# A change to a kernel

A Trainium2 kernel in raw Bass. Each change is traced through the code before it is run; then its result is given, and at the end why.

## The kernel

This version passes the check below. Parts that the changes do not touch are left out, as marked.

~~~python
from contextlib import ExitStack
from dataclasses import dataclass
from typing import Callable
import numpy as np
import concourse.bass as bass
from concourse import mybir
ALU = mybir.AluOpType
ACT = mybir.ActivationFunctionType
AX = mybir.AxisListType
F32 = mybir.dt.float32
F32R = mybir.dt.float32r
BF16 = mybir.dt.bfloat16
I32 = mybir.dt.int32
B, S, D = 32, 128, 128
H, HD = 16, 8
G = 2
NG = B // G
GT = G * S
# ... lines 19 to 21 left out
PARTS = 3
WINDOWS = ((0, PARTS), (1, PARTS), (2, PARTS))
ROWS = sum(hi - lo for lo, hi in WINDOWS) * HD
HALVES = 2
HH = H // HALVES
BASE = 64
# ... lines 28 to 31 left out
class At:
    STEPS = G * RING
    def __init__(self, reg, k):
        self.reg, self.k = reg, k
# ... lines 36 to 49 left out
    def has(self, lo, hi):
        return self.reg is not None or lo <= self.k <= hi
# ... lines 52 to 58 left out
class Semaphores:
    def __init__(self, nc):
        self.nc, self.made, self.kept = nc, [], []
# ... lines 62 to 75 left out
    def clear(self):
        with self.nc.Block() as block:
            @block.gpsimd
            def _(pool):
# ... lines 80 to 82 left out
class Stage:
    def __init__(self, semaphores, name):
        self.semaphores, self.name = semaphores, name
    def __call__(self, label):
        self.semaphores.made.append(self.semaphores.nc.alloc_semaphore(f"{self.name}_{label}"))
        return self.semaphores.made[-1]
    def keep(self, label):
        self.semaphores.kept.append(self.semaphores.nc.alloc_semaphore(f"{self.name}_{label}"))
# ... lines 91 to 98 left out
                emit(At(i, k))
        k = loop_to
    for k in range(k, last + 1):
        emit(At(None, k))
def joined_steps(engine, lead, lead_emit, emit, first, loops, last, handed=None, ask=0):
    def lead_step(t):
        if handed is not None and t.reg is None and t.k == lead.join - ask:
            engine.wait_ge(handed, 1)
        lead_emit(t)
    if lead is None:
        steps(engine, emit, first, loops, last)
        return
    steps(engine, lead_step, lead.begun, lead.loops, lead.join - 1)
    offset = lead.join - first
    for k in range(lead.join, lead.last + 1):
        lead_step(At(None, k))
        emit(At(None, k - offset))
    steps(engine, emit, lead.last + 1 - offset, loops, last)
@dataclass
class Program:
    sp: Callable
    pool: Callable
    dve: Callable
    act: Callable
    pe: Callable
class Ahead:
    def __init__(self):
        self.lead = None
    def steps(self):
        return range(self.lead.first, self.lead.begun)
# ... lines 129 to 141 stand in the diff
        return self.sources(self.splits[self.LATE:])
# ... lines 143 to 149 stand in the diff
            engine.dma_start(staging, source).then_inc(loaded, 16)
    def spread_bias(self, engine, by_rel_stored):
        source, by_rel_dram, _ = self.by_rel
        copies = KVH * S // D
        engine.dma_start(by_rel_dram.ap().rearrange("h (p i) r -> (h p) i r", i=copies), source[:].unsqueeze(1).to_broadcast([D, copies, RELS])).then_inc(by_rel_stored, 16)
    def load_bias(self, sp, by_rel_stored, bias_loaded):
        _, by_rel_dram, bias = self.by_rel
        sp.wait_ge(by_rel_stored, 16)
        for h in range(KVH):
            sp.dma_start(bias[:, h % 2, h // 2, :], bass.AP(by_rel_dram, h * S * RELS + S - 1, [[RELS - 1, S], [1, S]])).then_inc(bias_loaded, 16)
        sp.wait_ge(bias_loaded, 16 * KVH)
    def take_hi(self, nc, act, i, early_loaded, late_loaded, hi_made):
        if i == 0:
            act.wait_ge(early_loaded, 16 * len(self.early()))
        if i == self.n_early():
            act.wait_ge(late_loaded, 16 * len(self.late()))
        whole, hi, _ = self.split_pieces()[i]
        nc.scalar.copy(hi, whole).then_inc(hi_made, 1)
    def take_lo(self, nc, pool, i, hi_made, lo_made):
        whole, hi, lo = self.split_pieces()[i]
        pool.wait_ge(hi_made, i + 1)
        nc.gpsimd.tensor_tensor(lo, whole, hi.bitcast(F32), ALU.subtract).then_inc(lo_made, 1)
    def fold(self, nc, pool, i, folds_loaded, fold_step):
        staging, _, halves, total, factor = self.folds[i]
        if i == 0:
            pool.wait_ge(folds_loaded, 16 * len(self.sources(self.folds)))
        else:
            pool.wait_ge(fold_step, 3 * i)
        nc.gpsimd.tensor_tensor(halves[:], staging[:, 0:2], staging[:, 2:4], ALU.add).then_inc(fold_step, 1)
        pool.wait_ge(fold_step, 3 * i + 1)
# ... lines 180 to 182 left out
class Norm:
    SLOTS = 8
    def __init__(self, nc, ctx):
        def sb(label, shape):
            return ctx.enter_context(nc.sbuf_tensor(label, shape, F32))
        self.stats = sb("norm_stats", [S, self.SLOTS, 6])
        self.moments = sb("norm_moments", [S, self.SLOTS, 2])
        self.var_eps = sb("norm_var_eps", [S, self.SLOTS])
        self.eps = sb("norm_eps", [S, self.SLOTS])
        self.minus_half = sb("norm_minus_half", [S, self.SLOTS])
        self.one = sb("norm_one", [S, self.SLOTS])
        self.mean = sb("norm_mean", [S, B])
        self.rstd = sb("norm_rstd", [S, B])
# ... lines 196 to 218 left out
class Opening:
    PIECES = (0, 4, 8, 16, 24, 32)
    def __init__(self, nc, sem, ctx, a, x_sb, norm, ident, identb, by_rel):
        def sb(label, shape, dt=F32):
            return ctx.enter_context(nc.sbuf_tensor(f"load_{label}", shape, dt))
        self.a, self.x_sb, self.norm, self.ident, self.identb, self.by_rel = a, x_sb, norm, ident, identb, by_rel
        self.table = sb("table", [BUCKETS, REP, D])
        self.table_halves = sb("table_halves", [BUCKETS, 2, D])
        self.table_mean = sb("table_mean", [BUCKETS, D])
        self.buckets = sb("buckets", [BUCKETS, RELS])
        self.ones = sb("ones", [SHIFT, HH, GT], BF16)
        self.stats, self.moments, self.var_eps = sb("stats", [S, B, 6]), sb("moments", [S, B, 2]), sb("var_eps", [S, B])
        self.ident_step, self.stats_taken, self.moments_ready = sem("ident_step"), sem("stats_taken"), sem("moments_ready")
        self.var_ready, self.rstd_ready = sem("var_ready"), sem("rstd_ready")
        self.table_loaded, self.fold_step, self.rel_made, self.rel_ready = sem("table_loaded"), sem("fold_step"), sem("rel_made"), sem("rel_ready")
        self.ones_ready, self.ones_placed = sem("ones_ready"), sem("ones_placed")
        self.x_loaded = [sem(f"x_loaded{i}") for i in range(len(self.PIECES) - 1)]
    def batches(self, i):
        return range(self.PIECES[i], self.PIECES[i + 1])
    def piece_of(self, batch):
        return next(i for i in range(len(self.PIECES) - 1) if batch in self.batches(i))
# ... lines 240 to 246 left out
    def place_ones(self, engine, QK):
        engine.wait_ge(self.ones_ready, 1)
        for p in range(RING):
            for half in range(HALVES):
                at = half * BASE + ROWS
                engine.dma_start(QK[p][at:at + SHIFT, 1], self.ones[:]).then_inc(self.ones_placed, 16)
# ... lines 253 to 284 left out
    def keep_table(self, nc, act, ps_rel):
        act.wait_ge(self.rel_made, 1)
        nc.scalar.copy(self.by_rel[:], ps_rel).then_inc(self.rel_ready, 1)
def head_attention(nc, sem, name, x_sb, norm, ident, identb, QK, layers, mask, scale, prepare, opening, make_lead, staging, make_follow, handed):
    with ExitStack() as ctx:
        tiles = ExitStack()
        def sb(label, shape, dt=F32):
            return tiles.enter_context(nc.sbuf_tensor(f"{name}_{label}", shape, dt))
        def psum(label, shape, dt=F32):
            return tiles.enter_context(nc.psum_tensor(f"{name}_{label}", shape, dt))
# ... lines 295 to 301 left out
        NL = len(layers)
        NB_ALL, NG_ALL = NL * B, NL * NG
        kv_src = [source for _, source in layers]
        wq, wk, wv, wo = ([sb(f"w{c}{i}", [D, D]) for i in range(NL)] for c in "qkvo")
        bq, bk, bv = ([sb(f"b{c}{i}", [D, 1]) for i in range(NL)] for c in "qkv")
        bo = [sb(f"bo{i}", [S, D]) for i in range(NL)]
# ... lines 308 to 321 left out
        qk_dram = [nc.dram_tensor(f"{name}_qk_parts{p}", (2, PARTS, D, GT), BF16) for p in range(RING)]
# ... lines 323 to 335 left out
        loaded, qk_loaded = [sem(f"loaded{i}") for i in range(NL)], [sem(f"qk_loaded{i}") for i in range(NL)]
# ... lines 337 to 339 left out
        prep_early, prep_late, prep_folds = sem("prep_early"), sem("prep_late"), sem("prep_folds")
        prep_hi, prep_lo, prep_fold = sem("prep_hi"), sem("prep_lo"), sem("prep_fold")
# ... lines 342 to 346 left out
        q_made = sem("q_made")
        qk_made = sem("qk_made")
        qk_ready = sem("qk_ready")
        v_made = sem("v_made")
        v_ready = sem("v_ready")
        split_step = sem("split_step")
        qk_stored = [sem.keep(f"qk_stored{p}") for p in range(2)]
        qk_placed = [sem(f"qk_placed{p}") for p in range(RING)]
        max_scored = sem("max_scored")
        max_taken = sem("max_taken")
        shift_hi = sem("shift_hi")
        shiftT_made = sem("shiftT_made")
        shiftT_ready = sem("shiftT_ready")
        shift_placed = [sem(f"shift_placed{p}") for p in range(2)]
        exp_scored = sem("exp_scored")
        exp_done = sem("exp_done")
        pv_done = sem("pv_done")
        spread_ready = sem("spread_ready")
        spread_turned = sem("spread_turned")
        recip_ready = sem("recip_ready")
        o_ready = sem("o_ready")
        oT_made = sem("oT_made")
        oT_ready = sem("oT_ready")
        y_made = sem("y_made")
        x_biased = sem("x_biased")
        x_done = sem("x_done")
        stats_taken = sem("stats_taken")
        LOADS = 4 + 3 * masked
        N_SPLIT = 4 + masked
        SPLITS = N_SPLIT + 4
# ... lines 377 to 389 stand in the diff
            engine.wait_ge(x_done, NB_ALL)
        tiles.close()
        staging.close()
        follow = make_follow(ctx, normed, over, opening and opening.stats[:].rearrange("s b c -> s (b c)"))
        def slot(t, ahead=0):
            return (t.k // G + ahead) % RING
        def layer_of(t, group):
            return min((t.k // G + group) // NG, NL - 1)
        def layer_at(t, batch):
            return min((t.k + batch) // B, NL - 1)
        def kv_of(t, group):
            return xnT if kv_src[layer_of(t, group)] is None else kvT
        def rows_of(half, n):
            return slice(half * BASE, half * BASE + n)
        def heads_of(v):
            return slice(v * HU, (v + 1) * HU)
        def q_turn(t):
            first = t.reg is None and t.k // G == -FA
            return t.k % 2 == (1 if first and lead is not None else 0) and t.has(-2 * FA, 2 * NG_ALL - 2 - 2 * FA)
        def v_heads(tile):
            return tile[:, :, SLOT:SLOT + H * TILE].rearrange("s j (h d) -> s j h d", d=TILE)
        def load_qk_weights(engine, i):
            w = layers[i][0]
            for dst, src in ((wq, w["q"]), (wk, w["k"]), (bq, w["bq"]), (bk, w["bk"])):
                engine.dma_start(dst[i][:], src).then_inc(qk_loaded[i], 16)
        def load_vo_weights(engine, i):
            w = layers[i][0]
            for dst, src in ((wv, w["v"]), (wo, w["o"]), (bv, w["bv"]), (bo, w["bo"])):
                engine.dma_start(dst[i][:], src).then_inc(loaded[i], 16)
        def sp_program(sp):
            if kv_src[0] is not None:
                sp.dma_start(kvT[0][:], kv_src[0][:, 0:GT]).then_inc(kv_loaded[0], 16)
            if opening is not None:
                for i in range(len(Opening.PIECES) - 1):
                    opening.load_x(sp, i)
                opening.place_ones(sp, QK)
            for i in range(0 if opening is None else 1, NL):
# ... lines 427 to 434 left out
            if lead is not None:
                prepare.load(sp, 0, 1, prepare.early(), prep_early)
            follow.sp_start(sp)
            def emit(t):
                if t.has(-2 * LA, 2 * NG_ALL - 1 - 2 * LA):
                    p, half = slot(t, LA), t.k % 2
                    if half == 0:
                        if opening is not None and t.k == -2 * LA:
                            sp.wait_ge(opening.ones_placed, 16 * HALVES * RING)
                        sp.wait_ge(qk_stored[p % 2], t.pair(16, LA, 1))
                        apart(sp, t, turns_sp)
                        need(sp, exp_scored, t.batch(PAIRS))
                        apart(sp, t, turns_sp)
                    row = 0
                    for lo, hi in WINDOWS:
                        n = (hi - lo) * HD
                        source = bass.AP(qk_dram[p], half * HH * GT, [[H * GT, n], [(PARTS + lo) * D * GT, 2], [1, HH * GT]])
                        sp.dma_start(QK[p][half * BASE + row:half * BASE + row + n].rearrange("r c h t -> r c (h t)"), source).then_inc(qk_placed[p], 16)
                        row += n
                if t.has(1 - MA, NB_ALL - MA):
                    p, j = (t.k + MA - 1) // G % RING, (t.k + MA - 1) % G
                    turned = shiftT[(t.k + MA - 1) % 2]
                    sp.wait_ge(shiftT_ready, t.batch(1, MA))
                    apart(sp, t, turns_sp)
                    for i in range(SHIFT):
                        at = ROWS + i
                        sp.dma_start(QK[p][at:at + BASE + 1:BASE, 0, :, j * S:j * S + S], turned[:, i, :]).then_inc(shift_placed[(t.k + MA - 1) % 2], 16)
                to = layer_of(t, FA + 1)
                if kv_src[to] is not None and t.k % 2 == 0 and t.has(-2 * FA, 2 * NG_ALL - 4 - 2 * FA):
                    p = slot(t, FA + 1)
                    need(sp, v_made, t.group(1, FA + 2 - RING))
                    apart(sp, t, turns_sp)
                    need(sp, qk_made, t.group(1, FA + 2 - RING))
                    apart(sp, t, turns_sp)
# ... lines 469 to 475 stand in the diff
                if t.reg is None and 0 <= t.k - CLEAR < CLEARS and follow.sp_clear is not None:
                    follow.sp_clear(sp, t.k - CLEAR)
                if t.reg is None and t.k == NB_ALL - 2 and follow.sp_tables is not None:
                    follow.sp_tables(sp)
            steps(sp, emit, FIRST, LOOPS, LAST)
            follow.sp(sp)
        def pool_program(pool):
            pool.sem_inc(rstd_ready, norm.SLOTS // G)
            if opening is not None:
                opening.make_ident(nc, pool)
            for p in range(RING):
                nc.gpsimd.memset(V[p][:], 0.0).then_inc(v_zeroed, 1)
                if p == 1 and opening is not None:
                    opening.finish(nc, pool, 0)
            pool.wait_ge(v_zeroed, RING)
            for p in range(RING):
                nc.gpsimd.memset(v_heads(V[p])[:, :, :, HD:HD + 1], 1.0).then_inc(v_filled, 1)
            if opening is not None:
                opening.finish(nc, pool, 1)
                opening.finish(nc, pool, 2)
            def split(t):
                a = 0
                made = parts[slot(t, FA) % 2]
                need(pool, qk_stored[slot(t, FA) % 2], t.pair(16, FA))
                apart(pool, t, turns_pool)
                for c in range(2):
                    pool.wait_ge(qk_ready, t.group(2, FA * 2 + c + 1))
                    apart(pool, t, turns_pool)
                    full = qk_full[:, c, :]
                    hi, mid, lo = (made[:, c, r if c == 0 else PARTS - 1 - r] for r in range(PARTS))
# ... lines 506 to 509 left out
                        pool.wait_ge(split_step, t.group(SPLITS, FA * SPLITS + a))
                        apart(pool, t, turns_pool)
                    if masked and c == 0:
                        did(nc.gpsimd.tensor_tensor(qm[:].rearrange("f (j q) -> f j q", j=G), full.rearrange("f (j q) -> f j q", j=G),
                                                    any_all[:].unsqueeze(1).to_broadcast([D, G, S]), ALU.mult))
                        full = qm[:]
                    did(nc.gpsimd.tensor_scalar(hi, full, 1.0, 0.0, ALU.mult, ALU.add))
                    did(nc.gpsimd.tensor_tensor(rest[:], full, hi, ALU.subtract))
                    did(nc.gpsimd.tensor_scalar(mid, rest[:], 1.0, 0.0, ALU.mult, ALU.add))
                    did(nc.gpsimd.tensor_tensor(lo, rest[:], mid, ALU.subtract))
                p = slot(t, FA)
                need(pool, qk_placed[p], t.turn(96, 0, 2 * FA))
                apart(pool, t, turns_pool)
                pool.dma_start(qk_dram[p].ap().rearrange("c r f t -> f (c r) t"), made[:].rearrange("f c r t -> f (c r) t")).then_inc(qk_stored[p % 2], 16)
            def emit(t):
                even = t.k % 2 == 0
                if masked and t.reg is None and t.k == FIRST:
                    pool.wait_ge(mask_step, 8)
                if not even and t.has(1 - 2 * FA, 2 * NG_ALL - 1 - 2 * FA):
                    split(t)
                    of = layer_of(t, FA)
                    if t.k == 2 * (of * NG - FA) + 1:
                        pool.wait_ge(loaded[of], 16 * LOADS)
                    pool.wait_ge(xn_ready, t.group(1, FA + 1))
                    xg = x_sb[:, bass.ds(t.group(G, (FA - of * NG) * G), G), :]
                    nc.gpsimd.tensor_tensor(xg, xg, bo[of][:].unsqueeze(1).to_broadcast([S, G, D]), ALU.add).then_inc(x_biased, 1)
                if opening is not None and t.reg is None and t.k in OPEN_POOL:
                    opening.finish(nc, pool, OPEN_POOL[t.k])
                if even and t.has(4, NB_ALL + 2):
                    pool.wait_ge(moments_ready, t.group(1, -1))
# ... lines 540 to 550 stand in the diff
                if t.reg is None:
                    for j in FRONTS.get(t.k, ()):
                        follow.pool_front(pool, Turn(None, j))
            joined_steps(pool, lead, lead and lead.pool, emit, FIRST, LOOPS, LAST)
            follow.pool(pool)
        def dve_program(dve):
            if opening is not None:
                norm.constants(nc)
                nc.vector.memset(opening.ones[:], 1.0).then_inc(opening.ones_ready, 1)
                opening.take_stats(nc, dve, 0)
                opening.take_stats(nc, dve, 1)
            def read_masks():
                nc.vector.memset(ones[:], 1.0).then_inc(mask_step, 1)
                dve.wait_ge(loaded[0], 16 * LOADS)
                nc.vector.tensor_scalar(keep[:], mask_in[:], 0.0, None, ALU.not_equal).then_inc(mask_step, 1)
                dve.wait_ge(mask_step, 2)
                nc.vector.tensor_reduce(row_any[:], keep[:, 0, :], AX.X, ALU.max).then_inc(mask_step, 1)
            def make_drops():
                dve.wait_ge(mask_step, 4)
                nc.vector.tensor_scalar(any_all[:], ps_xv[:, 0, 0:S], 1.0, None, ALU.min).then_inc(mask_step, 1)
                dve.wait_ge(mask_step, 5)
                nc.vector.tensor_scalar(keep[:], keep[:], -1.0, 1e30, ALU.add, ALU.mult).then_inc(mask_step, 1)
                dve.wait_ge(mask_step, 6)
                nc.vector.tensor_scalar(drop_q[:], keep[:, 0, :], row_any[:, 0:1], None, ALU.mult).then_inc(mask_step, 1)
                nc.vector.tensor_tensor(drop_k[:], keep[:, 1, :], any_all[:], ALU.mult).then_inc(mask_step, 1)
                dve.wait_ge(mask_step, 8)
            def normalise(t):
                need(dve, xnT_made, t.group(1, FA + 1))
                if layer_of(t, FA + 1) > 0:
                    dve.wait_ge(rstd_ready, t.group(1, FA + 2 - NG + norm.SLOTS // G))
# ... lines 581 to 588 left out
            def maxima(t, v):
                if t.has(-MA, NB_ALL - MA - 1):
# ... lines 591 to 595 left out
            def emit(t):
# ... lines 597 to 600 left out
                if t.has(3, NB_ALL + 2):
# ... lines 602 to 604 left out
                if t.has(1 - MA, NB_ALL - MA):
# ... lines 606 to 610 left out
                if not odd and t.has(4, NB_ALL + 2):
# ... lines 612 to 619 left out
                if t.has(1, NB_ALL):
# ... lines 621 to 626 left out
                if t.has(2, NB_ALL + 1):
# ... lines 628 to 635 left out
                if t.reg is None:
                    for j in FRONTS.get(t.k, ()):
                        follow.dve_front(dve, Turn(None, j))
                    if t.k == NB_ALL - 1:
                        follow.dve_logits(dve)
                    if t.k == NB_ALL:
                        follow.dve_choose(dve)
                    if t.k == NB_ALL + 1:
# ... lines 644 to 650 left out
        def act_program(act):
# ... lines 652 to 659 left out
            def emit(t):
                now, nxt, prev = t.has(0, NB_ALL - 1), t.has(1 - MA, NB_ALL - MA), t.has(1, NB_ALL)
# ... lines 662 to 669 left out
                if t.has(2, NB_ALL + 1):
# ... lines 671 to 675 left out
                    nc.scalar.activation(oT[:], ps_out[:, 0, :], ACT.Identity, bias=bv[of][:, 0:1]).then_inc(oT_ready, 1)
# ... lines 677 to 680 left out
                if t.reg is None and t.k == NB_ALL:
                    follow.act_route(act)
                if front:
                    act.wait_ge(xnT_made, t.group(1, FA + 1))
                    need(act, qk_made, t.group(1, FA + 1 - RING))
                    need(act, v_made, t.group(1, FA + 1 - RING))
                    nc.scalar.copy(xnT[slot(t, FA)][:], ps_xv[:, 0, :]).then_inc(xnT_ready, 1)
                if now:
                    exponents(t, 1)
                if q_turn(t):
                    if t.k // G == layer_of(t, FA) * NG - FA:
                        act.wait_ge(qk_loaded[layer_of(t, FA)], 64)
                    act.wait_ge(q_made, t.group(1, FA + 1))
                    need(act, split_step, t.group(SPLITS, (FA - 1) * SPLITS + N_SPLIT))
                    nc.scalar.activation(qk_full[:, 0, :], ps_qk[:, 0, :], ACT.Identity, bias=bq[layer_of(t, FA)][:, 0:1]).then_inc(qk_ready, 1)
                if t.k % 2 == 1 and t.has(1 - 2 * FA, 2 * NG_ALL - 1 - 2 * FA):
                    act.wait_ge(qk_made, t.group(1, FA + 1))
                    need(act, split_step, t.group(SPLITS, FA * SPLITS))
                    nc.scalar.activation(qk_full[:, 1, :], ps_qk[:, 1, :], ACT.Identity, bias=bk[layer_of(t, FA)][:, 0:1]).then_inc(qk_ready, 1)
                if t.k % 2 == 1 and t.has(1 - 2 * VA, 2 * NG_ALL - 1 - 2 * VA):
                    if t.k == 1 - 2 * VA:
                        act.wait_ge(v_filled, RING)
                    act.wait_ge(v_made, t.group(1, VA + 1))
                    need(act, pv_done, t.group(PAIRS * G, 0))
                    nc.scalar.copy(v_heads(V[slot(t, VA)])[:, :, :, 0:HD], ps_xv[:, 1, :].rearrange("s (j h d) -> s j h d", j=G, d=HD)).then_inc(v_ready, 1)
                if lead is None and t.reg is None and BULK[0] <= t.k < BULK[1]:
                    prepare.load(act, t.k - BULK[0], BULK[1] - BULK[0], prepare.early(), prep_early)
                if opening is not None and t.reg is None and t.k == LAST - 8:
                    act.wait_ge(opening.rel_ready, 1)
                    prepare.spread_bias(act, by_rel_stored)
                if t.reg is None and WORK <= t.k < WORK + 16 and prepare.folds:
                    prepare.load(act, t.k - WORK, 16, prepare.sources(prepare.folds), prep_folds)
# ... lines 713 to 725 stand in the diff
                    for j in FRONTS.get(t.k, ()):
                        follow.act_front(act, Turn(None, j))
            joined_steps(act, lead, lead and lead.act, emit, FIRST, LOOPS, LAST, handed)
            follow.act(act)
        def pe_program(pe):
            if opening is not None:
                pe.wait_ge(opening.ident_step, 3)
            def count_masks():
                pe.wait_ge(mask_step, 3)
                nc.tensor.matmul(ps_xv[:, 0, 0:S], ones[:], keep[:, 1, :], start=True, stop=True).then_inc(mask_step, 1)
            def take_banks(t):
                if t.k == FIRST:
                    pe.wait_ge(lead.qk_ready, 2 * NG - 2)
                if t.k == 1 - 2 * FA:
                    pe.wait_ge(lead.qk_ready, 2 * NG)
                if t.k == -MA:
                    pe.wait_ge(lead.biased, B)
                if t.k == 0:
                    pe.wait_ge(lead.pT_ready, B)
                    pe.wait_ge(lead.v_ready, NG)
                    pe.wait_ge(lead.o_ready, B)
                if t.k == 1:
                    pe.wait_ge(lead.x_done, B)
            def scores(t, v):
                with_max, with_exp = t.has(-MA, NB_ALL - MA - 1), t.has(0, NB_ALL - 1)
                q_of, e_of = (t.k + MA) // G % RING, slot(t)
                max_of, exp_of = (slice(j * S, (j + 1) * S) for j in ((t.k + MA) % G, t.k % G))
                if with_max:
                    if v == 0:
                        pe.wait_ge(qk_placed[q_of], t.turn(96, 1, MA))
# ... lines 756 to 803 left out
            def project_q(t):
# ... lines 805 to 809 left out
                if t.has(1 - MA, NB_ALL - MA):
                    pe.wait_ge(shiftT_ready, t.batch(1, MA))
                nc.tensor.matmul(ps_qk[:, 0, :], wq[of][:], xnT[p][:], start=True, stop=True).then_inc(q_made, 1)
            def project_k(t):
# ... lines 814 to 817 left out
                if t.has(1 - MA, NB_ALL - MA):
# ... lines 819 to 849 left out
            def emit(t):
                even = t.k % 2 == 0
                now, nxt, prev = t.has(0, NB_ALL - 1), t.has(1 - MA, NB_ALL - MA), t.has(1, NB_ALL)
# ... lines 853 to 864 left out
                if t.has(2, NB_ALL + 1):
# ... lines 866 to 873 left out
                if t.has(2, NB_ALL + 1):
# ... lines 875 to 883 left out
                if t.reg is None:
                    if t.k == NB_ALL - 3:
                        pe.wait_ge(max_taken, PAIRS * NB_ALL)
# ... lines 887 to 896 left out
KVH, WD = 4, 64
FEAT = KVH * WD
REP = H // KVH
RELS = 2 * S
# ... lines 901 to 921 left out
def shared_heads(nc, sem, name, x_sb, norm, ident, folded, bias, ctx, bank_scores, bank_pT_v, bank_o, bank_xy, bank_k, bank_q):
    def sb(label, shape, dt=F32, side="left"):
        return ctx.enter_context(nc.sbuf_tensor(f"{name}_{label}", shape, dt, side=side))
# ... lines 925 to 970 left out
    def dve_step(t):
# ... lines 972 to 982 left out
        if t.has(-AHEAD, B - 1 - AHEAD):
# ... lines 984 to 986 left out
            nc.vector.tensor_tensor(scores[p][:], ps_scores[:, :, 0:2 * S].rearrange("q r (j k) -> q r j k", j=2), bias[:], ALU.add).then_inc(biased, 1)
# ... lines 988 to 1008 left out
    def act_step(t):
# ... lines 1010 to 1020 left out
        if t.has(-2, B - 3):
            act.wait_ge(max_ready, t.batch(1, 3))
            need(act, probs_ready, t.batch(1, 2))
            for s in range(KVH):
                last = nc.scalar.activation(E[:, s, :], scores[t.k % 2][:, s // 2, s % 2, :], ACT.Exp, bias=neg_max[t.k % 2][:, s:s + 1], accum_out=sums[:, s:s + 1])
# ... lines 1026 to 1120 left out
CHUNKS = (
    [(None, True)] * 2 + [(e, True) for e in range(EXP) for _ in range(2)],
# ... lines 1123 to 1156 left out
def experts(nc, sem, name, x_sb, norm, ident, QK, w, small, matrices, layer, out, ctx, normed, over):
# ... lines 1158 to 1161 left out
    n_up = sum(up for _, up in chunks)
# ... lines 1163 to 1166 left out
    def sb(label, shape, dt=F32, stack=ctx):
        return stack.enter_context(nc.sbuf_tensor(f"{name}_{label}", shape, dt))
# ... lines 1169 to 1196 left out
    def psum(label, shape):
        return ctx.enter_context(nc.psum_tensor(f"{name}_{label}", shape, F32))
# ... lines 1199 to 1243 left out
    def before(of, c):
        return sum(x <= c for x in of)
# ... lines 1246 to 1353 left out
    def route_find(dve, h, choice):
        these = half_of(h, B)
        source, top = (probs, others)[choice][:, these], best[:, choice, these]
        did(nc.vector.tensor_reduce(top, source, AX.X, ALU.max))
        did(nc.vector.tensor_tensor(hit[:, these], source, per_token(top), ALU.is_equal))
# ... lines 1359 to 1393 left out
    def dve_rest(dve):
# ... lines 1395 to 1434 left out
        def take_lo(t, c, group=0):
            if c in lo_by_dve:
                b = buffer(t, c, group)
                dve.wait_ge(hi_ready, t.batch(C, group * C + c + 1))
                need(dve, down_done, t.batch(C, group * C + c + 1 - HB))
                nc.vector.tensor_tensor(hidden_lo[b][:], hidden[b][:], hidden_hi[b][:].bitcast(F32), ALU.subtract).then_inc(lo_dve, 1)
        def emit(t):
            now, prev = t.has(0, NMG - 1), t.has(1, NMG)
            for c in range(C):
                if now:
                    make_hidden(t, c)
                if now and c > 0:
                    take_lo(t, c - 1)
                if prev and c == 0:
                    take_lo(t, C - 1, -1)
# ... lines 1450 to 1494 left out
    def act_rest(act):
# ... lines 1496 to 1502 left out
        def take_hi(t, c, group=0):
            b = buffer(t, c, group)
            act.wait_ge(hidden_ready, t.batch(C, group * C + c + 1))
            need(act, down_done, t.batch(C, group * C + c + 1 - HB))
            nc.scalar.copy(hidden_hi[b][:], hidden[b][:]).then_inc(hi_ready, 1)
# ... lines 1508 to 1513 left out
        def emit(t):
            now, prev = t.has(0, NMG - 1), t.has(1, NMG)
            for c in range(C):
                if now and not (t.reg is None and t.k == 0 and c < AHEAD):
                    squash(t, c)
                if now and c > 0:
                    take_hi(t, c - 1)
                if prev and c == 0:
                    take_hi(t, C - 1, -1)
# ... lines 1523 to 1551 left out
    def pe_rest(pe):
        over(pe)
        pe.sem_inc(y_turned, 1)
        def three(out, hi, lo, rhs_hi, rhs_lo, start, stop):
            nc.tensor.matmul(out, hi, rhs_hi, start=start, stop=False, skip_group_check=True)
            nc.tensor.matmul(out, lo, rhs_hi, start=False, stop=False, skip_group_check=True)
            return nc.tensor.matmul(out, hi, rhs_lo, start=False, stop=stop, skip_group_check=True)
# ... lines 1559 to 1624 left out
def sparse_experts(nc, sem, name, x_sb, norm, ident, QK, w, small, matrices, ctx, normed, over, blank, ahead):
    def sb(label, shape, dt=F32, stack=ctx):
        return stack.enter_context(nc.sbuf_tensor(f"{name}_{label}", shape, dt))
    def psum(label, shape):
        return ctx.enter_context(nc.psum_tensor(f"{name}_{label}", shape, F32))
# ... lines 1630 to 1641 left out
    before, ones = sb("before", [S, S], BF16), sb("ones", [S, S], BF16)
# ... lines 1643 to 1683 left out
    scattered = [[sem.keep(f"scattered{h}_{choice}") for choice in range(2)] for h in range(2)]
# ... lines 1685 to 1827 left out
    def route_find(dve, h, choice):
        these = half(h, B)
        source, top = (probs, others)[choice][:, these], best[:, choice, these]
        if choice == 0:
            dve.wait_ge(squashed, 2 * h + 2)
        did(nc.vector.tensor_reduce(top, source, AX.X, ALU.max))
        did(nc.vector.tensor_tensor(hit[:, these], source, per_token(top), ALU.is_equal))
# ... lines 1835 to 1887 left out
    def dve_rest(dve):
# ... lines 1889 to 1894 left out
        def take_lo(u):
            dve.wait_ge(hi_ready, u + 1)
            need(dve, last_done, u - 2)
            nc.vector.tensor_tensor(hT_lo[u % 3][:], ps_hT[:, u % 2, 0:F], hT_hi[u % 3][:].bitcast(F32), ALU.subtract).then_inc(lo_ready, 1)
# ... lines 1899 to 1919 left out
        for u in range(FIRST, LAST + 1):
# ... lines 1921 to 1924 left out
            if exists(u + TURN_H):
                take_lo(u + TURN_H)
# ... lines 1927 to 1977 left out
    def act_rest(act):
# ... lines 1979 to 1983 left out
        def take_hi(u):
            act.wait_ge(hT_made, u + 1)
            need(act, last_done, u - 2)
            nc.scalar.copy(hT_hi[u % 3][:], ps_hT[:, u % 2, 0:F]).then_inc(hi_ready, 1)
# ... lines 1988 to 1998 left out
        for u in range(FIRST, LAST + 1):
            if exists(u + LAG):
                squash(u + LAG)
            if exists(u + TURN_H):
                take_hi(u + TURN_H)
# ... lines 2004 to 2011 left out
            for front, at in enumerate(LEAD_FRONT):
                if u - at in (2, 4, 6):
                    ahead.lead.act_early(front, (u - at) // 2 - 1)
# ... lines 2015 to 2037 left out
    def pe_rest(pe):
# ... lines 2039 to 2065 left out
        def last_products(u):
# ... lines 2067 to 2071 left out
            for c in range(2):
                at = bass.ds(expert[u] * 2 + c, 1) if routed(u) else slice(c, c + 1)
                both = down[:, at].rearrange("f a p d -> f (a p d)")
# ... lines 2075 to 2095 left out
        for u in range(FIRST, LAST + 1):
# ... lines 2097 to 2111 left out
            for front, at in enumerate(LEAD_FRONT):
                if u - at in (1, 3, 5):
                    ahead.lead.pe_early(front, (u - at) // 2)
# ... lines 2115 to 2120 left out
def decoder(nc, a, out):
    scale = HD ** -0.5
    with ExitStack() as ctx:
        def sb(stack, label, shape, dt=F32):
            return stack.enter_context(nc.sbuf_tensor(label, shape, dt))
# ... lines 2126 to 2128 left out
        bias = sb(ctx, "bias", [S, 2, 2, S])
# ... lines 2130 to 2132 left out
        def heads(sem, name, layers, mask, prepare, opening, make_lead, staging, make_follow):
            names = ("q", "k", "v", "o", "bq", "bk", "bv", "bo")
            return head_attention(nc, sem, name, x_sb, norm, ident, identb, QK, [({c: a[f"{layer}_{c}"] for c in names}, kv) for layer, kv in layers],
                           mask, scale, prepare, opening, make_lead, staging, make_follow, None if make_lead is None else handed)
        def counts(layer):
            n = len(CHUNKS[layer])
            return {"gate": n, "up": sum(up for _, up in CHUNKS[layer]), "down": n}
        def matrices(stack, layer):
            if layer == 0:
                n = (EXP + 1) * 2
                return [*(sb(stack, f"experts0_gate_up_{part}", [128, 2 * n, 128], F32R) for part in ("hi", "lo")), sb(stack, "experts0_down", [128, n, 2, 128], F32R)]
            return [sb(stack, f"experts{layer}_{kind}_{part}", [128, n, 128], F32R)
                    for kind, n in counts(layer).items() for part in ("hi", "lo")]
        def splits(staging, layer, made):
            whole = [sb(staging, f"experts{layer}_whole{i}", [128, len(CHUNKS[layer]), 128]) for i in range(Prepare.LATE)]
            if layer == 0:
                gate_up_hi, gate_up_lo, down = made
                n = (EXP + 1) * 2
                first, second = slice(0, n), slice(n, 2 * n)
                return [(whole[0], a["experts0_gate_up"][:, first], gate_up_hi[:, first], gate_up_lo[:, first]),
                        (whole[1], a["experts0_gate_up"][:, second], gate_up_hi[:, second], gate_up_lo[:, second]),
                        (whole[0], a["experts0_down"], down[:, :, 0, :], down[:, :, 1, :])]
            return [(whole[i % Prepare.LATE][:, 0:n], a[f"experts{layer}_{kind}"], *made[2 * i:2 * i + 2])
                    for i, (kind, n) in enumerate(counts(layer).items())]
        def router_tiles(stack, layer):
            return [sb(stack, f"experts{layer}_{c}", [D, n]) for c, n in (("router", SLOTS), ("router_bias", SLOTS), ("rank", EXP))]
        def mixture(sem, layer, small, made):
            name = f"experts{layer}"
            def follow(stack, normed, over, blank):
                w = {c: a[f"{name}_{c}"] for c in ("router", "router_bias", "rank")}
                if layer == 0:
                    w["tables"] = a[f"{name}_tables"]
                    return sparse_experts(nc, sem, name, x_sb, norm, ident, QK, w, small, made, stack, normed, over, blank, ahead)
                return experts(nc, sem, name, x_sb, norm, ident, QK, w, small, made, layer, out, stack, normed, over)
            return follow
        with ExitStack() as shared:
            folded = [sb(shared, f"shared1_{c}", [D, FEAT]) for c in "qkvo"]
            with ExitStack() as first:
                made = matrices(first, 0)
                small = router_tiles(first, 0)
                with ExitStack() as staging:
                    by_rel = sb(staging, "by_rel", [D, RELS])
                    by_rel_dram = nc.dram_tensor("by_rel_dram", (KVH, S, RELS), F32)
                    to_split = splits(staging, 0, made)
                    halves = sb(staging, "halves", [D, 2, FEAT])
                    folds = [(sb(staging, f"shared1_{c}_whole", [D, REP, FEAT]), a[f"shared1_{c}"], halves, total, factor)
# ... lines 2179 to 2185 stand in the diff
                made = matrices(second, 1)
                small = router_tiles(second, 1)
                with ExitStack() as staging:
                    shared_sem = sems.stage("shared1")
                    def lead(stack, *banks):
                        ahead.lead = shared_heads(nc, shared_sem, "shared1", x_sb, norm, ident, folded, bias, stack, *banks)
                        first_sems.release()
                        return ahead.lead
                    late = heads(sems.stage("cross1"), "cross1", (("cross1", a["ctxT"]),), (a["mask"], a["maskT"]), Prepare(splits(staging, 1, made)), None,
                          lead, staging, mixture(sems.stage("experts1"), 1, small, made))
        with nc.Block() as block:
            @block.sync
            def _(sp):
                early.sp(sp)
                sp.sem_inc(finished, 1)
                sp.wait_ge(handed, 1)
                late.sp(sp)
            @block.gpsimd
            def _(pool):
                early.pool(pool)
                pool.wait_ge(finished, 4)
                for run in used:
                    pool.sem_clear(run)
                pool.sem_inc(handed, 1)
                late.pool(pool)
            @block.vector
            def _(dve):
                early.dve(dve)
                dve.sem_inc(finished, 1)
                late.dve(dve)
            @block.scalar
            def _(act):
# ... lines 2218 to 2221 left out
            def _(pe):
# ... lines 2223 to 2227 left out
def head_weights(name, wq, bq, wk, bk, wv, bv, wo, bo):
    each = H * HD // wk.shape[0]
    def heads(m):
        return np.repeat(m.reshape(-1, HD, *m.shape[1:]), each if m.shape[0] != H * HD else 1, axis=0)
# ... lines 2232 to 2234 left out
    def width_first(m):
        return np.swapaxes(heads(m), 0, 1).reshape(H * HD, *m.shape[1:])
# ... lines 2237 to 2242 left out
def layout(i):
# ... lines 2244 to 2252 left out
    def chunked(m):
        return np.moveaxis(m.reshape(m.shape[0], m.shape[1], -1, 128), 1, 0).reshape(m.shape[1], -1, 128)
    def chunked_down(m):
        return np.swapaxes(m.reshape(-1, 128, m.shape[-1]), 0, 1)
    def padded(*columns):
        m = np.zeros((columns[0].shape[0], SLOTS), np.float32)
        at = 0
        for c in columns:
            m[:, at:at + c.shape[1]] = c
            at += c.shape[1]
# ... lines 2263 to 2273 left out
    F = f["w1"].shape[2]
# ... lines 2275 to 2287 left out
    bucket = (np.abs(rel)[:, None] >= np.array(BOUNDS)).sum(1) + 16 * (rel > 0)
# ... lines 2289 to 2292 left out
def kernel(**inputs):
# ... lines 2294 to 2297 left out
    aps = {k[3:]: nc.dram_tensor(k, v.shape, mybir.dt.from_np(v.dtype), kind="ExternalInput").ap() for k, v in arrays.items()}
# ... lines 2299 to 2301 left out
~~~

## The check

Each version is built for the chip and then run in the instruction-level simulator with its race detector on. The run must end, and the outputs must be finite and agree with the reference within bounds. A version can fail by a data race, a semaphore race, a deadlock, NaN or inf, wrong values, a read of memory that it has not written, or a refusal by the build. The simulator fills memory that was never written with NaN and refuses most reads of bytes that still belong to an earlier tile. The race detector takes semaphore waits and drains, with what follows from them, as order. Queue order serves between TensorE's matmuls and transposes, except in the row-tile case below; on another engine it does not order a compute instruction's write after an earlier compute instruction's read, whatever the distance. It also counts as data races, when nothing orders them, two engines on one PSUM bank and 32-partition quadrant, reads included; two matmuls from different row tiles of one tiling mode into one bank and quadrant; and two Pool instructions in which different Q7 cores both read or both write the same 16 partitions, the cores being counted from each operand's start partition. A wait on an engine's compute instruction covers its earlier compute instructions. Most reads of SBUF or PSUM bytes last written under another tensor's name are refused, padding included.

## Change 1, to the kernel above

~~~diff
--- before.py
+++ after.py
@@ -129,13 +129,14 @@
 class Prepare:
     LATE = 2
     PIECES = 4
-    def __init__(self, splits=(), folds=(), by_rel=None):
-        self.splits, self.folds, self.by_rel = splits, folds, by_rel
-    def cuts(self, n):
-        at = [n * i // self.PIECES for i in range(self.PIECES + 1)]
+    def __init__(self, splits=(), folds=(), by_rel=None, shares=1):
+        self.splits, self.folds, self.by_rel, self.shares = splits, folds, by_rel, shares
+    def cuts(self, n, shares=1):
+        pieces = self.PIECES * shares
+        at = [n * i // pieces for i in range(pieces + 1)]
         return [slice(lo, hi) for lo, hi in zip(at, at[1:]) if hi > lo]
     def split_pieces(self):
-        return [(whole[:, cut], hi[:, cut], lo[:, cut]) for whole, source, hi, lo in self.splits for cut in self.cuts(source.shape[1])]
+        return [(whole[:, cut], hi[:, cut], lo[:, cut]) for whole, source, hi, lo in self.splits for cut in self.cuts(source.shape[1], self.shares)]
     def early(self):
         return self.sources(self.splits[:self.LATE])
     def late(self):
@@ -143,7 +144,7 @@
     def sources(self, found):
         return [(staging[:, cut], source[:, cut]) for staging, source, *_ in found for cut in self.cuts(source.shape[1])]
     def n_early(self):
-        return sum(len(self.cuts(source.shape[1])) for _, source, *_ in self.splits[:self.LATE])
+        return sum(len(self.cuts(source.shape[1], self.shares)) for _, source, *_ in self.splits[:self.LATE])
     def load(self, engine, step, of_steps, pieces, loaded):
         each = -(-len(pieces) // of_steps)
         for staging, source in pieces[step * each:(step + 1) * each]:
@@ -377,13 +378,13 @@
         FIRST, LAST = -2 * FA - 1, NB_ALL + 2
         LOOPS = [(i * B + 4, i * B + (20 if NL > 1 else 12)) for i in range(NL)]
         WORK, BULK = LOOPS[0][1], (-4, 4)
-        EACH = 2 if NL > 1 else 1
         LATE_LOAD = [WORK + 9 + 2 * i for i in range(4)] if NL > 1 else [WORK + 6, WORK + 7]
-        LATE_SPLIT, FOLDS = (NB_ALL - 11, NB_ALL - 7) if NL > 1 else (WORK + 10, NB_ALL - 12)
+        LATE_SPLIT, FOLDS = (NB_ALL - 12, NB_ALL - 7) if NL > 1 else (WORK + 10, NB_ALL - 12)
         CLEAR = NB_ALL - CLEARS + 1
         FRONTS = {NB_ALL - 4: (-1,), NB_ALL - 3: (0, 1), NB_ALL - 2: (2, 3), NB_ALL - 1: (4,), NB_ALL: (5,), NB_ALL + 2: (6,)}
         OPEN_POOL, OPEN_DVE = {1 - 2 * FA: 3, 3 - 2 * FA: 4}, {FIRST: 2, FIRST + 1: 3, FIRST + 2: 4}
-        SPLIT_PIECES = prepare.n_early()
+        SPLIT_PIECES, LATE_PIECES = prepare.n_early(), Prepare.PIECES * prepare.shares
+        KEPT = 1 if NL > 1 else 0
         def normed(engine, group):
             engine.wait_ge(rstd_ready, norm.SLOTS // G + NG_ALL - NG + (group + 1) * MG // G)
         def over(engine):
@@ -469,7 +470,7 @@
                     sp.dma_start(kvT[p][:], kv_src[to][:, bass.ds(t.group(GT, (FA + 1 - to * NG) * GT), GT)]).then_inc(kv_loaded[p], 16)
                 if t.reg is None and prepare.splits and t.k in LATE_LOAD:
                     if t.k == LATE_LOAD[0]:
-                        sp.wait_ge(prep_lo, Prepare.PIECES)
+                        sp.wait_ge(prep_lo, LATE_PIECES)
                     prepare.load(sp, LATE_LOAD.index(t.k), len(LATE_LOAD), prepare.late(), prep_late)
                 if prepare.by_rel is not None and t.k == LAST:
                     prepare.load_bias(sp, by_rel_stored, bias_loaded)
@@ -540,11 +541,11 @@
                     apart(pool, t, turns_pool)
                     norm.finish(nc, pool, (t.k - 4) % norm.SLOTS, t.group(G, (-2 - layer_of(t, -2) * NG) * G), G, var_ready, t.group(1, -1), rstd_ready)
                 if t.reg is None and prepare.splits:
-                    if 1 <= t.k - WORK <= EACH * SPLIT_PIECES and (t.k - WORK - 1) % EACH == 0:
-                        prepare.take_lo(nc, pool, (t.k - WORK - 1) // EACH, prep_hi, prep_lo)
+                    if 1 <= t.k - WORK <= SPLIT_PIECES - KEPT:
+                        prepare.take_lo(nc, pool, t.k - WORK - 1, prep_hi, prep_lo)
                     if 0 <= t.k - FOLDS < len(prepare.folds):
                         prepare.fold(nc, pool, t.k - FOLDS, prep_folds, prep_fold)
-                    if 0 <= t.k - LATE_SPLIT - 1 < Prepare.PIECES:
+                    if -KEPT <= t.k - LATE_SPLIT - 1 < LATE_PIECES:
                         prepare.take_lo(nc, pool, SPLIT_PIECES + t.k - LATE_SPLIT - 1, prep_hi, prep_lo)
                 if t.reg is None and t.k == WORK and follow.pool_blank is not None:
                     follow.pool_blank(pool)
@@ -713,13 +714,13 @@
                 if opening is not None and t.reg is None and t.k == FIRST + 7:
                     opening.keep_table(nc, act, ps_pv[:, 0:RELS])
                 if t.reg is None and prepare.splits:
-                    if 0 <= t.k - WORK < EACH * SPLIT_PIECES and (t.k - WORK) % EACH == 0:
-                        prepare.take_hi(nc, act, (t.k - WORK) // EACH, prep_early, prep_late, prep_hi)
-                    if 0 <= t.k - LATE_SPLIT < Prepare.PIECES:
+                    if 0 <= t.k - WORK < SPLIT_PIECES:
+                        prepare.take_hi(nc, act, t.k - WORK, prep_early, prep_late, prep_hi)
+                    if 0 <= t.k - LATE_SPLIT < LATE_PIECES:
                         prepare.take_hi(nc, act, SPLIT_PIECES + t.k - LATE_SPLIT, prep_early, prep_late, prep_hi)
                 if t.reg is None:
                     if t.k == NB_ALL - 3:
-                        act.wait_ge(prep_lo, SPLIT_PIECES + Prepare.PIECES)
+                        act.wait_ge(prep_lo, SPLIT_PIECES + LATE_PIECES)
                         need(act, prep_fold, 3 * len(prepare.folds))
                         if prepare.by_rel is not None:
                             act.wait_ge(by_rel_stored, 16)
@@ -2179,7 +2180,7 @@
                              for c, total, factor in zip("qkvo", folded, (1.0, 1.0 / REP, 1.0 / REP, 1.0))]
                     opening = Opening(nc, first_sems.stage("load"), staging, a, x_sb, norm, ident, identb, by_rel)
                     early = heads(first_sems.stage("heads0"), "heads0", (("self0", None), ("cross0", a["ctxT"])), None,
-                          Prepare(to_split, folds, (by_rel, by_rel_dram, bias)), opening, None, staging,
+                          Prepare(to_split, folds, (by_rel, by_rel_dram, bias), 2), opening, None, staging,
                           mixture(first_sems.stage("experts0"), 0, small, made))
                 used = first_sems.runs(first_sems.made)
             with ExitStack() as second:
~~~

### Trace

1. The diff, hunk by hunk.
 - `Prepare` gains `shares`. `cuts(n, shares)` makes `4 * shares` slices; `split_pieces` and `n_early` use it, while `sources` does not.
 - `EACH` goes. `LATE_SPLIT` for two layers becomes `NB_ALL - 12`. `LATE_PIECES` and `KEPT` appear.
 - SP waits `prep_lo` for `LATE_PIECES` before the late load.
 - Pool `take_lo` runs at every step, and the late range begins `KEPT` steps earlier.
 - ACT `take_hi` runs at every step, late count `LATE_PIECES`; its final wait is `SPLIT_PIECES + LATE_PIECES`.
 - The heads0 `Prepare` gets `shares=2`.
 - Touched: `whole[0]`, `whole[1]`, `gate_up_hi/lo`, `down`, `prep_hi`, `prep_lo`.

2. Piece counts for heads0. `source.shape[1]` is `n = (EXP + 1) * 2`. The value of `EXP` is left out. `cuts` drops empty slices, so eight pieces exist only if n >= 8, that is `EXP >= 3`. With n = 10 the edges are 0,1,2,3,5,6,7,8,10: eight non-empty slices. Then `n_early` is 16, `LATE_PIECES` is 4 * 2 = 8, and `split_pieces()` has 24 entries. A smaller `EXP` would make an index run off the list, but no printed line shows one that small.

3. Which steps are straight-line? NL = 2 and NB_ALL = 64, so `LOOPS` = [(4, 20), (36, 52)] and WORK = 20. The passing code does straight-line work at `t.k == WORK`, so a loop's upper end is outside it. Steps 20 to 35 and 52 to 66 have `t.reg is None`.

4. ACT early trips: `0 <= t.k - 20 < 16` gives steps 20 to 35, indices 0 to 15. First: step 20, i = 0, waits `prep_early` for 16 * 8 = 128. `early()` goes through `sources`, which still cuts in four, so two splits give eight DMAs, matching 128. Middle: step 27, i = 7. Last: step 35, i = 15. All are inside the straight-line part.

5. Pool early trips: `1 <= t.k - 20 <= 15` gives steps 21 to 35, indices 0 to 14. Is index 15 lost, since step 36 is in a loop? The late branch is `-1 <= t.k - 52 - 1 < 8`. At t.k = 52 it is -1, and the index is 16 - 1 = 15. At 53 it is 16, and at 60 it is 23. Every index is taken once, in order, so `prep_lo` ends at 24. The wait for index 15 is `prep_hi >= 16`, met by ACT at step 35.

6. ACT late trips: `0 <= t.k - 52 < 8` gives steps 52 to 59, indices 16 to 23. Index 16 equals `n_early()`, so `act.wait_ge(late_loaded, 16 * len(self.late()))` is issued before it. `late()` has four coarse DMAs, hence 64. SP issues them at 29, 31, 33, 35: `each` = ceil(4/4) = 1, one piece each, all issued before its second loop.

7. Could the late load overwrite `whole[0]` while it is still read? `splits[2]` reuses `whole[0]`. Its early readers are now indices 0 to 7 rather than 0 to 3. The SP wait `sp.wait_ge(prep_lo, LATE_PIECES)` asks for 8. Pool is the only incrementer, one per piece in order, so 8 means `take_lo` of indices 0 to 7 has completed. Each waited `prep_hi >= i + 1`, so the ACT reads are ordered too. Four would have left half of `whole[0]` in use; eight closes it.

8. Index 15 is delayed to step 52. It reads the last slice of `whole[1]`. The only late split uses `whole[0]`, so nothing reloads those bytes. Its high part was written at step 35 and is not written again. The delay costs no data.

9. Do the late pieces see landed data on Pool? Index 16 on Pool waits `prep_hi >= 17`. ACT made that increment after its wait for 64, so the DMA write precedes the Pool read.

10. Deadlock: SP at step 29 now needs Pool step 28 (index 7) and ACT step 27 (index 7); previously it needed Pool step 27. Does either depend on SP work after step 29? SP places Q and K for group `t.k // G + LA` and the shift rows for batch `t.k + MA - 1`. The shift rows for batch 27 come at SP step 28 - MA, and Q/K placement leads its score readers likewise. Pool's split needs `qk_placed[p]` of an earlier turn of the ring. The late-load wait stands at the end of SP step 29, behind all of that. No cycle appears. The exact `FA`, `LA`, `MA` are left out, but the dependence moves by only one Pool step.

11. The end: ACT step 61 (`NB_ALL - 3`) waits `prep_lo >= 24`. Pool reaches 24 at step 60 and needs ACT index 23 from step 59. Both come before ACT blocks. Pool also runs four folds at steps 57 to 60; both kinds share a step without sharing a written tile, and each keeps its own wait: fold i waits `fold_step >= 3 * i`.

12. Is there new overlap with what follows? `staging.close()` comes before `make_follow`, so the experts' tiles may lie over `whole[0]` and `whole[1]`. Late reads now last until Pool step 60, where they ended at 57, and `FRONTS` starts at step 60. On ACT the wait for 24 stands before `follow.act_front` at step 61; on Pool the take stands before `pool_front` in step 60, though queue order alone would not order a later write there. What front -1 touches is left out. The folds read `staging` tiles through step 60, and `by_rel`, first in the same stack, is released only by ACT's step 61 wait on `by_rel_stored`. The split, fold and `by_rel` tiles in the staging region are therefore handed over by ACT's step 61 gate, which now counts all 24 pieces. Some doubt stays with the unseen front lines.

13. The cross1 instance: NL = 1, `shares` = 1, WORK = 12, `KEPT` = 0, `LATE_PIECES` = 4. `EACH` was 1 there, so the take conditions reduce to the former ones and `LATE_SPLIT` stays 22. Nothing moves.

14. Operands: the same ACT copy and Pool `tensor_tensor`, SBUF to SBUF, over narrower slices of the same tiles. The Trainium skill "PSUM — Partial Sum Buffer" bars Pool from PSUM, and none is touched. There is no new allocation.

15. Weighing: the piece count, the SP threshold, the kept piece and the final wait agree at 16, 8, index 15 and 24. The riskiest access is the late DMA into `whole[0]`, closed by `sp.wait_ge(prep_lo, LATE_PIECES)`. The remaining risk is a data race between late Pool reads at steps 58 to 60 and unseen follow-on writes at the same addresses. The forecast is a pass.

Verdict before the run: it passes the check (chance of passing: 86 in 100).

### Result

The version passed the check. It also gave the right result on a Trainium2 chip.

## Why change 1 passed

A near version deadlocked:

~~~text
DeadlockException: Deadlock detected!
simulate(): machine quiescent with 33 timeline(s) still parked — deadlock:
  core 0 I-11121: parked on SemWait { wait: SyncWait { sync_type: semaphore, id: 135, ant_name: Some("heads0_prep_lo"), wait_mode: sem_ge_imm, wait_value: Some(24), wait_reg: None }, receive_overhead_ns: 4 }
  core 0 I-17828: parked on SemWait { wait: SyncWait { sync_type: semaphore, id: 184, ant_name: Some("experts0_xnT_ready"), wait_mode: sem_ge_imm, wait_value: Some(2), wait_reg: None }, receive_overhead_ns: 29 }
[cut]
~~~

From that version to this one:

~~~diff
--- before.py
+++ after.py
@@ -385,4 +385,5 @@
         OPEN_POOL, OPEN_DVE = {1 - 2 * FA: 3, 3 - 2 * FA: 4}, {FIRST: 2, FIRST + 1: 3, FIRST + 2: 4}
         SPLIT_PIECES, LATE_PIECES = prepare.n_early(), Prepare.PIECES * prepare.shares
+        KEPT = 1 if NL > 1 else 0
         def normed(engine, group):
             engine.wait_ge(rstd_ready, norm.SLOTS // G + NG_ALL - NG + (group + 1) * MG // G)
@@ -541,9 +542,9 @@
                     norm.finish(nc, pool, (t.k - 4) % norm.SLOTS, t.group(G, (-2 - layer_of(t, -2) * NG) * G), G, var_ready, t.group(1, -1), rstd_ready)
                 if t.reg is None and prepare.splits:
-                    if 1 <= t.k - WORK <= SPLIT_PIECES:
+                    if 1 <= t.k - WORK <= SPLIT_PIECES - KEPT:
                         prepare.take_lo(nc, pool, t.k - WORK - 1, prep_hi, prep_lo)
                     if 0 <= t.k - FOLDS < len(prepare.folds):
                         prepare.fold(nc, pool, t.k - FOLDS, prep_folds, prep_fold)
-                    if 0 <= t.k - LATE_SPLIT - 1 < LATE_PIECES:
+                    if -KEPT <= t.k - LATE_SPLIT - 1 < LATE_PIECES:
                         prepare.take_lo(nc, pool, SPLIT_PIECES + t.k - LATE_SPLIT - 1, prep_hi, prep_lo)
                 if t.reg is None and t.k == WORK and follow.pool_blank is not None:
~~~

The place most easily broken is piece index 15. With two layers `WORK` is 20, and the second loop covers steps 36 to 51, where `t.reg` is set and no split work is emitted.

The near version's Pool test was `1 <= t.k - WORK <= SPLIT_PIECES`, which asks for steps 21 to 36. Step 36 is never straight-line, so index 15 was dropped. Its late branch, `0 <= t.k - LATE_SPLIT - 1 < LATE_PIECES`, added eight more. That gives 15 + 8 = 23 increments of `prep_lo`, while ACT waits for `SPLIT_PIECES + LATE_PIECES` = 24. The message shows this wait: `heads0_prep_lo`, `wait_value: Some(24)`, parked at I-11121. The parked wait on `experts0_xnT_ready` is likely downstream.

Here `KEPT` is 1. The early range ends at step 35 with index 14, and `-KEPT <= t.k - LATE_SPLIT - 1` admits step 52, which takes index 16 - 1 = 15. Steps 53 to 60 take 16 to 23, so the count reaches 24. The deferred piece lies in `whole[1]`, which the late load does not rewrite.

The rule comes from the code: each piece the final wait counts needs one emitted increment at a step with `t.reg is None`. The near version on a chip was not run.

The trace in hindsight. Step 5 decided it: it asked whether index 15 is lost at step 36 and found it at step 52. Steps 6, 7 and 11 recount correctly: 64 for the late load, 8 for `whole[0]`, 24 at the end.

Step 11's "fold i waits `fold_step >= 3 * i`" holds only for i > 0: fold 0 waits `folds_loaded` instead.

Besides ACT's step 61 wait on `by_rel_stored` in step 12, `load_bias` also has `sp.wait_ge(by_rel_stored, 16)`, emitted at `LAST`, step 66, for its read of `by_rel_dram`.

Step 2 rested on the left-out `EXP`; the near version's wait value of 24 confirms 16 + 8. Step 10 argued with the left-out `FA`, `LA` and `MA`; the pass settles that no cycle arises in the simulator. Step 12's doubt about unseen front lines is settled for the race detector by the pass; the chip run gave the right result.

To carry over. When work is spread over more steps of a schedule with rolled loops, list the straight-line steps and count the increments emitted there against the final wait. If a piece is deferred past a loop, check that its source buffer is not reloaded meanwhile.
